# A change to a kernel

A Trainium2 kernel in raw Bass. Each change is traced through the code before it is run; then its result is given, and at the end why.

## The inputs

The reference program's inputs, by name, type and shape:

~~~text
L0_attn_hidden_states: float32 [1, 2048, 256]
L0_attn_q_w: float32 [256, 256]
L0_attn_q_b: float32 [256]
L0_attn_k_w: float32 [256, 256]
L0_attn_k_b: float32 [256]
L0_attn_v_w: float32 [256, 256]
L0_attn_v_b: float32 [256]
L0_attn_o_w: float32 [256, 256]
L0_attn_o_b: float32 [256]
L0_ffn_w_gate: float32 [256, 1024]
L0_ffn_w_up: float32 [256, 1024]
L0_ffn_w_down: float32 [1024, 256]
L1_attn_Wq: float32 [256, 2048]
L1_attn_bq: float32 [2048]
L1_attn_Wk: float32 [256, 2048]
L1_attn_bk: float32 [2048]
L1_attn_Wv: float32 [256, 2048]
L1_attn_bv: float32 [2048]
L1_attn_Wo: float32 [2048, 256]
L1_attn_bo: float32 [256]
L1_ffn_Wg: float32 [16, 256]
L1_ffn_W1: float32 [16, 176, 256]
L1_ffn_W3: float32 [16, 176, 256]
L1_ffn_W2: float32 [16, 256, 176]
L1_ffn_Ws1: float32 [352, 256]
L1_ffn_Ws3: float32 [352, 256]
L1_ffn_Ws2: float32 [256, 352]
~~~

## The kernel

This version passes the check below. Parts that the changes do not touch are left out, as marked.

~~~python
from contextlib import ExitStack
import concourse.bass as bass
from concourse import mybir
F32 = mybir.dt.float32
FR = mybir.dt.float32r
BF16 = mybir.dt.bfloat16
ALU = mybir.AluOpType
ACT = mybir.ActivationFunctionType
AX = mybir.AxisListType
P = 128
T = 2048
D = 256
KT = D // P
NT = T // P
CH = 512
NCH = T // CH
TC = CH // P
# ... lines 18 to 27 left out
NH = 16
HD = 128
# ... lines 30 to 32 left out
FROM = 1
E = 16
INTER1 = 176
SHARED = 352
ROWS = E * INTER1 + SHARED
NI1 = -(-ROWS // P)
GT = 5
NG = NI1 // GT
GW = 3 * D
GCOLS = GT * (GW + P)
SEMS = {
    "a": ("xn_rdy xT_ps xh_rdy xl_rdy q_ps kv_ps qs_rdy kvs_rdy vh_rdy vl_rdy rel_rdy mn_rdy ex_rdy "
          "f_rdy f_hi f_lo kva_ps kva_add gu_ps th_rdy s_rdy h_rdy ab_rdy win_rdy cnt_rdy hm_rdy "
# ... lines 46 to 54 stand in the diff
    with ExitStack() as top:
        def sem(name):
            return top.enter_context(nc.semaphore(name))
        def sbuf(stack, name, shape, dt):
            return stack.enter_context(nc.sbuf_tensor(name, shape, dt))
        sems = {f"{k}_{s}": sem(f"{k}_{s}") for k, names in SEMS.items() for s in names}
        acc = sbuf(top, "acc", [P, NT, D], F32)
        xTh = sbuf(top, "xTh", [P, KT, T], FR)
        xTl = sbuf(top, "xTl", [P, KT, T], FR)
        ident = sbuf(top, "ident", [P, P], F32)
        cb = sbuf(top, "cb", [P, NT, E + 1], F32)
        ps = top.enter_context(nc.psum_tensor("ps", [P, 8, CH], F32))
        mv = sbuf(top, "mv", [P, NT, 2], F32)
        rstd = sbuf(top, "rstd", [P, NT], F32)
        layer0(nc, top, d, acc, xTh, xTl, ident, ps, mv, rstd, sem, sems, sbuf)
        route(nc, d, acc, xTh, xTl, ident, cb, ps, mv, rstd, sem, sems, sbuf)
        attention(nc, d, acc, xTh, xTl, ident, ps, sem, sems, sbuf)
        experts(nc, d, acc, xTh, xTl, ident, cb, ps, sem, sems, sbuf)
        stored = sem("stored")
        with nc.Block() as block:
            @block.sync
            def _(sp):
                sp.dma_start(out[0].rearrange("(t p) d -> p t d", p=P), acc[:]).then_inc(stored, 16)
                sp.wait_ge(stored, 16)
def layer0(nc, top, d, acc, xTh, xTl, ident, ps, mv, rstd, sem, sems, sbuf):
    with ExitStack() as st:
# ... lines 81 to 93 left out
        with ExitStack() as s0:
            stg = sbuf(s0, "stg", [P, 2, STG], F32)
            bst = sbuf(s0, "bst", [P, NT, 6], F32)
            with nc.Block() as block:
                @block.sync
                def _(sp):
# ... lines 100 to 102 left out
                    for k in range(W0_COLS // STG):
                        if k >= 2:
                            sp.wait_ge(w_hi, k - 1)
                            sp.wait_ge(w_lo, k - 1)
                        sp.dma_start(stg[:, k % 2, :], d["w0"][:, k * STG:(k + 1) * STG]).then_inc(w_in[k % 2], 16)
                    sp.dma_start(ident[:], d["ident"]).then_inc(c_in, 16)
                    sp.dma_start(bd[:], d["bd"]).then_inc(c_in, 16)
                    sp.dma_start(bqc[:], d["bq0"]).then_inc(c_in, 16)
                    sp.dma_start(bkv[:], d["bkv0"].partition_broadcast(P)).then_inc(c_in, 16)
                    sp.dma_start(bo[:], d["bo0"].partition_broadcast(P)).then_inc(c_in, 16)
                    sp.wait_ge(c_in, 80)
# ... lines 114 to 145 left out
PARTS = ((0, 0), (0, 1), (1, 0))
def layer0_chunks(nc, d, acc, qfh, qfl, ident, ps, mv, rstd, wh, wl, bqc, bkv, kvacc, vh, vl, sems, sbuf):
    with ExitStack() as st:
# ... lines 149 to 179 left out
        with nc.Block() as block:
            @block.tensor
            def _(pe):
                with pe.Fori(0, NCH) as n:
# ... lines 184 to 210 left out
                    def gate_up(i):
                        bank = 2 + 2 * (i % 3)
# ... lines 213 to 310 left out
            def _(dve):
                with dve.Fori(0, NCH) as n:
# ... lines 313 to 339 left out
                    for i in range(NI0):
                        s = i // 4
                        u = n * NI0 + i
                        bank = 2 + 2 * (i % 3)
# ... lines 344 to 469 left out
def route(nc, d, acc, xTh, xTl, ident, cb, ps, mv, rstd, sem, sems, sbuf):
    G = 4
    with ExitStack() as st:
        wg = sbuf(st, "wg", [P, KT, E], F32)
# ... lines 474 to 492 left out
        with nc.Block() as block:
# ... lines 494 to 532 left out
            def _(pool):
                pool.memset(cb[:, :, E:E + 1], 1.0)
                pool.wait_ge(wg_in, FROM + 48)
                with pool.Fori(0, NCH) as n:
                    pool.wait_ge(xn_rdy, FROM + n * TC + TC)
                    a = acc[:, bass.ds(n * TC, TC), :]
                    nc.gpsimd.tensor_tensor(a, a, bo[:].unsqueeze(1).broadcast_to([P, TC, D]), ALU.add).then_inc(bo_add, 1)
            @block.vector
            def _(dve):
                dve.wait_ge(wg_hi, FROM + 1)
                nc.vector.tensor_tensor(wgl[:], wg[:], wgh[:].bitcast(F32), ALU.subtract).then_inc(wg_lo, 1)
                with dve.Fori(0, NCH) as n:
                    dve.wait_ge(xT_ps, FROM + n * KT)
                    for j in range(TC):
                        t = n * TC + j
                        nc.vector.tensor_scalar(xn[:, j, :], acc[:, bass.ds(t, 1), :].rearrange("p a b -> p (a b)"),
                                                mv[:, bass.ds(t, 1), 0:1].rearrange("p a b -> p (a b)"), rstd[:, bass.ds(t, 1)],
                                                ALU.subtract, ALU.mult).then_inc(xn_rdy, 1)
                    dve.wait_ge(xs_lo, FROM + n)
                    for kt in range(KT):
                        dve.wait_ge(xc_hi, FROM + n * KT + kt + 1)
                        nc.vector.tensor_tensor(xcl[:, kt, :], ps[:, kt, :], xch[:, kt, :].bitcast(F32), ALU.subtract).then_inc(xc_lo, 1)
                    dve.wait_ge(xc_lo, FROM + n * KT + KT)
                    nc.vector.tensor_copy(xTl[:, :, bass.ds(n * CH, CH)], xcl[:].bitcast(F32)).then_inc(xs_lo, 1)
                    nc.vector.tensor_copy(xTh[:, :, bass.ds(n * CH, CH)], xch[:].bitcast(F32)).then_inc(xs_hi, 1)
                    lg = ps[:, 2, 0:TC * E].rearrange("p (t e) -> p t e", t=TC)
                    V = 16
                    def step(k, ins):
                        ins.then_inc(v_rdy, 1)
                        dve.wait_ge(v_rdy, FROM + n * V + k)
                    dve.wait_ge(lg_ps, FROM + n + 1)
                    step(1, nc.vector.tensor_reduce(m1[:], lg, AX.X, ALU.max))
                    nc.vector.tensor_tensor(ex[:], lg, m1[:].unsqueeze(2).broadcast_to([P, TC, E]), ALU.subtract).then_inc(mx_rdy, 1)
                    dve.wait_ge(ex_rdy, FROM + n + 1)
# ... lines 567 to 593 left out
                    step(15, nc.vector.tensor_tensor(e0, e0, e1, ALU.add))
                    step(16, nc.vector.tensor_reduce(rk[:], e0, AX.X, ALU.add))
                    nc.vector.scalar_tensor_tensor(cb[:, bass.ds(n * TC, TC), 0:E], rk[:], 4.0, sc[:], ALU.is_lt, ALU.mult)
def attention(nc, d, acc, xTh, xTl, ident, ps, sem, sems, sbuf):
    NP = (T * NH) // (NH * P)
    TILE = [NP - 1 - p for p in range(NP)]
    CK = [-(-(t + 1) // TC) for t in TILE]
    PR = [-(-c // 2) for c in CK]
    cumc = [sum(CK[:i]) for i in range(NP + 1)]
# ... lines 603 to 608 stand in the diff
    AT = {4: 0, 5: 1, 6: 2, 7: 3, 8: 4, 9: 5, 10: 6, 11: 7, 12: 8, 13: 9, 14: 10}
    QAT = {1: 1, 2: 2, 3: 3}
# ... lines 611 to 617 stand in the diff
        wkh = sbuf(st, "wkh", [P, WKV], FR)
# ... lines 619 to 625 stand in the diff
        kTl = sbuf(st, "kTl", [P, T], FR)
        v2 = sbuf(st, "v2", [P, NT, 2, HD], FR)
        qs = sbuf(st, "qs", [P, T], F32)
# ... lines 629 to 656 stand in the diff
        def pair(p, q):
            return min(2 * CH, (TILE[p] + 1) * P - q * 2 * CH)
        def group(p, c):
            return min(TC, TILE[p] + 1 - c * TC)
        def chunks(p):
# ... lines 662 to 667 stand in the diff
                sp.dma_start(kst[:], d["wkv1"][:, 0, :]).then_inc(k_in, 16)
                for k in range(KT):
# ... lines 670 to 681 stand in the diff
                    sp.dma_start(ost[:], d["wo1"][:, bass.ds(h, 1), :].rearrange("p a b -> p (a b)")).then_inc(o_in, 16)
            @block.tensor
            def _(pe):
                def unit(k, g):
                    kind, r, bank = UNITS[k]
                    if k == 0:
                        pe.wait_ge(wk_hi, FROM + g + 1)
                        pe.wait_ge(wk_lo, FROM + g + 1)
                    if kind == "q" and r == 0:
                        pe.wait_ge(xq_rdy, FROM + 2 * g + 2)
                    for e in range(k - 1, -1, -1):
                        if UNITS[e][2] == bank:
                            if UNITS[e][0] == "q":
                                pe.wait_ge(q_rdy, FROM + 4 * g + QN[e] + 1)
                            else:
                                pe.wait_ge(pj_rd, FROM + 8 * g + KN[e] + 1)
# ... lines 698 to 714 left out
                    m.then_inc(pj_ps, 1)
                def qk(p, c):
                    w = scores(p, c)
                    i = TILE[p]
                    last = c == CK[p] - 1
# ... lines 720 to 724 left out
                    if c % 2 == 0:
                        m.then_inc(s_ps, 1)
                def turn(p, k, h):
                    c = chunks(p)[k]
                    n = cumc[p] + k
                    pe.wait_ge(pt_lo, FROM + h * NC + n - 1)
                    if n == 0:
                        pe.wait_ge(pj_rd, FROM + 8 * h + 8)
                    pe.wait_ge(ex_rdy, FROM + h * NPR + pexp(p, c))
                    for j in range(group(p, c)):
# ... lines 735 to 769 stand in the diff
                    pe.wait_ge(q_lo, FROM + 4 * h + 1)
                    pe.wait_ge(pj_rd, FROM + 8 * h + 6)
                    for c in chunks(0):
                        if c == 1:
                            pe.wait_ge(pj_rd, FROM + 8 * h + 7)
                        qk(0, c)
# ... lines 776 to 796 stand in the diff
                    for k in range(4):
# ... lines 798 to 807 stand in the diff
                        unit(AT[i], h + 1)
                pe.wait_ge(wq_lo, FROM + KT)
                pe.wait_ge(b_bf, FROM + 2)
                for k in range(UN - 1):
                    unit(k, 0)
                head(0, True, False)
# ... lines 814 to 844 stand in the diff
                    c = chunks(p)[k]
# ... lines 846 to 853 stand in the diff
                    if q == PR[p] - 1:
                        act.wait_ge(nb_rdy, FROM + h * NP + p + 1)
                        act.wait_ge(T_ps, FROM + h * NC + (cumc[p - 1] if p else 0))
                        act.wait_ge(rs_rdy, FROM + h * NP + max(p - 1, 0))
                    nc.scalar.activation(pr[:, p % 2, q * 2 * CH:q * 2 * CH + w],
# ... lines 859 to 899 stand in the diff
                        wk_split(h + 1)
                    if i in AT and not last:
                        unit_hi(AT[i], h + 1)
                    if i == QNEXT and not last:
                        q_split(h + 1, 0)
# ... lines 905 to 911 stand in the diff
                for k in range(UN - 1):
                    unit_hi(k, 0)
                q_split(0, 0)
                for i in range(NP):
                    step(i, 0, True, False)
# ... lines 917 to 971 stand in the diff
                    kind, r, bank = UNITS[k]
                    if kind == "q":
                        dve.wait_ge(pj_ps, FROM + g * UN + k + 1)
                        dve.wait_ge(q_lo, FROM + 4 * g)
                        nc.vector.tensor_tensor(qs[:].rearrange("p (t c) -> p c t", c=QC)[:, r * TC:(r + 1) * TC, :],
                                                ps[:, bank, :].rearrange("p (c t) -> p c t", c=TC),
# ... lines 978 to 991 stand in the diff
                    nc.vector.tensor_tensor(qTl[:, c], qs[:, c], qTh[:, c].bitcast(F32), ALU.subtract).then_inc(q_lo, 1)
                def maximum(p, q, h):
                    dve.wait_ge(s_ps, FROM + h * NPR + cump[p] + PR[p] - q)
                    nc.vector.tensor_reduce(mx[:, p % 2, q:q + 1], ps[:, 2 * q:2 * q + 2, :].rearrange("p a b -> p (a b)")[:, 0:pair(p, q)],
                                            AX.X, ALU.max).then_inc(mx_s, 1)
                def bias(p, h):
                    dve.wait_ge(mx_s, FROM + h * NPR + cump[p + 1])
                    if PR[p] == 2:
                        nc.vector.tensor_scalar(nb[:, p % 2:p % 2 + 1], mx[:, p % 2, 0:1], mx[:, p % 2, 1:2], -SCALE,
                                                ALU.max, ALU.mult).then_inc(nb_rdy, 1)
                    else:
                        nc.vector.tensor_scalar(nb[:, p % 2:p % 2 + 1], mx[:, p % 2, 0:1], -SCALE, None, ALU.mult).then_inc(nb_rdy, 1)
                def lo(p, k, h):
                    c = chunks(p)[k]
# ... lines 1006 to 1013 stand in the diff
                    src = rs[:, q % 2, 0:1]
# ... lines 1015 to 1038 stand in the diff
                        lo(i, k, h)
                    if b < NP:
# ... lines 1041 to 1046 stand in the diff
                        unit_lo(AT[i], h + 1)
                    if i == QNEXT and not last:
                        q_split(h + 1, 0)
                def head(h, first, last):
                    maximum(0, 1, h)
                    maximum(0, 0, h)
                    bias(0, h)
                    for i in range(NP):
                        step(i, h, first, last)
# ... lines 1056 to 1062 stand in the diff
                head(0, True, False)
                with dve.Fori(1, NH - 1) as h:
                    head(h, False, False)
# ... lines 1066 to 1073 stand in the diff
    W1, W3, W2, SEL = 0, KT * P, 2 * KT * P, GW
    TWC = GW + P
    LAG = 2
    with ExitStack() as st:
        wst = sbuf(st, "est", [P, GT, TWC], F32)
        wh = sbuf(st, "ewh", [P, GT, TWC], FR)
        wl = sbuf(st, "ewl", [P, GT, TWC], FR)
        cT32 = sbuf(st, "cT32", [P, TC, P], F32)
        cTh = sbuf(st, "cTh", [P, T], FR)
        cTl = sbuf(st, "cTl", [P, T], FR)
# ... lines 1084 to 1088 left out
        (cp, cT_ps, ct_hi, ct_lo, w_in, w_hi, w_lo, g_ps, u_ps, c_ps, th_rdy, s_rdy, h_rdy, hc_rdy, h_hi, h_lo, y_ps, y_add) = [
            sems["e_" + s] for s in SEMS["e"]]
        with nc.Block() as block:
            @block.sync
            def _(sp):
                sp.dma_start(wst[:], d["wexp"][:, 0:GT, :]).then_inc(w_in, 16)
                with sp.Fori(1, NG) as g:
                    sp.wait_ge(w_hi, FROM + g * GT)
                    sp.wait_ge(w_lo, FROM + g * GT)
                    sp.dma_start(wst[:], d["wexp"][:, bass.ds(g * GT, GT), :]).then_inc(w_in, 16)
            @block.tensor
            def _(pe):
# ... lines 1101 to 1108 left out
                with pe.Fori(0, NG) as g:
                    def up(u):
# ... lines 1111 to 1118 left out
                        bank = 3 * (u % 2)
# ... lines 1120 to 1131 left out
                    def down(u):
                        ch, k = divmod(u, GT)
                        pe.wait_ge(h_lo, FROM + g * U + u + 1)
                        if k == 0:
                            pe.wait_ge(y_add, FROM + g * NCH + ch)
                        for t in range(TC):
                            for i, (a, b) in enumerate(PARTS):
                                m = nc.tensor.matmul(ps[:, 6 + t // 2, (t % 2) * D:(t % 2 + 1) * D],
                                                     hp[a][:, u % RING, t * P:(t + 1) * P], w[b][:, k, W2:W2 + D],
                                                     start=k == 0 and i == 0 and t % 2 == 0, stop=k == GT - 1 and i == 2,
                                                     skip_group_check=True)
# ... lines 1143 to 1149 left out
            def _(act):
# ... lines 1151 to 1153 left out
                with act.Fori(0, NG) as g:
# ... lines 1155 to 1158 left out
                    def split(u):
                        act.wait_ge(hc_rdy, FROM + g * U + u + 1)
                        if u >= RING:
                            act.wait_ge(y_ps, FROM + g * U + u - RING + 1)
                        nc.scalar.activation(hh[:, u % RING, :], h32[:, u % 3, :], ACT.Copy).then_inc(h_hi, 1)
# ... lines 1164 to 1171 left out
            def _(pool):
                with pool.Fori(0, NG) as g:
                    for u in range(U):
                        pool.wait_ge(h_hi, FROM + g * U + u + 1)
                        nc.gpsimd.tensor_tensor(hl[:, u % RING, :], h32[:, u % 3, :], hh[:, u % RING, :].bitcast(F32),
                                                ALU.subtract).then_inc(h_lo, 1)
            @block.vector
            def _(dve):
                nc.vector.memset(cT32[:], 0.0).then_inc(cp, 1)
                dve.wait_ge(cp, FROM + 1)
                for n in range(NCH):
# ... lines 1183 to 1186 left out
                    nc.vector.tensor_tensor(cTl[:, n * CH:(n + 1) * CH], ps[:, 0, :], cTh[:, n * CH:(n + 1) * CH].bitcast(F32),
                                            ALU.subtract).then_inc(ct_lo, 1)
                with dve.Fori(0, NG) as g:
                    for k in range(GT):
                        dve.wait_ge(w_hi, FROM + g * GT + k + 1)
                        nc.vector.tensor_tensor(wl[:, k, :], wst[:, k, :], wh[:, k, :].bitcast(F32), ALU.subtract).then_inc(w_lo, 1)
                    for u in range(U):
                        n = g * U + u
                        ch, k = divmod(u, GT)
                        bank = 3 * (u % 2)
# ... lines 1197 to 1199 left out
                        nc.vector.scalar_tensor_tensor(t, t, 1.0, ps[:, bank, :], ALU.add, ALU.mult).then_inc(s_rdy, 1)
# ... lines 1201 to 1203 left out
                        nc.vector.scalar_tensor_tensor(h, t, 0.5, ps[:, bank + 1, :], ALU.mult, ALU.mult).then_inc(h_rdy, 1)
                        dve.wait_ge(h_rdy, FROM + n + 1)
                        dve.wait_ge(c_ps, FROM + n + 1)
                        nc.vector.tensor_tensor(h, h, ps[:, bank + 2, :], ALU.mult).then_inc(hc_rdy, 1)
                        def add(chunk):
                            a = acc[:, chunk * TC:(chunk + 1) * TC, :].rearrange("p a b -> p (a b)")
                            dve.wait_ge(y_ps, FROM + g * U + (chunk + 1) * GT)
                            dve.wait_ge(y_add, FROM + g * NCH + chunk)
                            nc.vector.tensor_tensor(a, a, ps[:, 6:8, :].rearrange("p a b -> p (a b)"), ALU.add).then_inc(y_add, 1)
# ... lines 1213 to 1217 left out
def kernel(**inputs):
# ... lines 1219 to 1222 left out
    def rows(w):
        return w.reshape(-1, P, w.shape[1]).transpose(1, 0, 2)
    gate = g["L0_ffn_w_gate"].reshape(KT, P, SG, P, 4).transpose(1, 2, 4, 0, 3)
    up = g["L0_ffn_w_up"].reshape(KT, P, SG, P, 4).transpose(1, 2, 4, 0, 3)
    down = g["L0_ffn_w_down"].reshape(SG, P, 4, D).transpose(1, 0, 2, 3)
    w0 = np.concatenate([
        rows(g["L0_attn_q_w"].T).reshape(P, -1), rows(g["L0_attn_o_w"].T).reshape(P, -1),
        np.concatenate([rows(g["L0_attn_k_w"].T), rows(g["L0_attn_v_w"].T)], 2).reshape(P, -1),
        np.stack([gate, up], 3).reshape(P, -1), down.reshape(P, -1)], 1)
# ... lines 1232 to 1238 stand in the diff
    def units(routed, shared):
        return np.concatenate([routed.reshape(-1, D), shared, zero], 0)
    w1 = units(g["L1_ffn_W1"], g["L1_ffn_Ws1"]).reshape(NI1, P, KT, P).transpose(3, 0, 2, 1)
    w3 = units(g["L1_ffn_W3"], g["L1_ffn_Ws3"]).reshape(NI1, P, KT, P).transpose(3, 0, 2, 1)
    w2 = units(g["L1_ffn_W2"].transpose(0, 2, 1), g["L1_ffn_Ws2"].T).reshape(NI1, P, D).transpose(1, 0, 2)
    owner = np.minimum(np.arange(ROWS) // INTER1, E)
    sel = np.zeros((P, NI1 * P), np.float32)
    sel[owner, np.arange(ROWS)] = 1.0
    wexp = np.concatenate([w1.reshape(P, NI1, -1), w3.reshape(P, NI1, -1), w2, sel.reshape(P, NI1, P)], 2)
    i = np.arange(P)
    data = {
# ... lines 1250 to 1256 stand in the diff
    }
    nc = bacc.Bacc("TRN2", target_bir_lowering=False, num_devices=1)
    arrays, aps = {}, {}
    for name, a in data.items():
        a = np.ascontiguousarray(a)
        arrays["in_" + name] = a
        aps[name] = nc.dram_tensor("in_" + name, a.shape, mybir.dt.from_np(a.dtype), kind="ExternalInput").ap()
    out = nc.dram_tensor("out", _OUTS[0][0], F32, kind="ExternalOutput").ap()
    build(nc, aps, out)
    r = run_bass_kernel_spmd(nc, [arrays], core_ids=[0])
    return r.results[0]["out"]
~~~

## The check

Each version is built for the chip and then run in the instruction-level simulator with its race detector on. The run must end, and the outputs must be finite and agree with the reference within bounds. A version can fail by a data race, a semaphore race, a deadlock, NaN or inf, wrong values, a read of memory that it has not written, or a refusal by the build. The simulator fills memory that was never written with NaN and refuses most reads of bytes that still belong to an earlier tile.

## Change 1, to the kernel above

~~~diff
--- before.py
+++ after.py
@@ -46,9 +46,8 @@
           "hs_hi hs_lo y_ps y_add").split(),
     "b": "kz_rdy kz_hi kz_lo nd_ps den_rdy rec_rdy at_rdy at_hi at_lo o_ps o_add ob_add bs_rdy ag_rdy sd".split(),
     "r": "wg_in wg_hi wg_lo xn_rdy xT_ps xc_hi xc_lo xs_hi xs_lo lg_ps mx_rdy ex_rdy v_rdy c_rdy bo_add".split(),
-    "t": ("wq_in wq_hi wq_lo k_in o_in wk_hi wk_lo wo_hi wo_lo xq_rdy pj_ps q_rdy q_hi q_lo pj_hi pj_rd s_ps mx_s "
-          "nb_rdy ex_rdy rsum rs_rdy T_ps pt_hi pt_lo pv_ps ov_rdy o_rdy oT_ps o_hi o_lo y_ps yb_rdy y_add b_in "
-          "b_bf bk_rdy bv_rdy").split(),
+    "t": ("wq_in wq_hi wq_lo k_in o_in wk_hi wk_lo wo_hi wo_lo xq_rdy pj_ps q_rdy q_hi q_lo k_hi pj_rd v_hi v_lo s_ps mx_s "
+          "nb_rdy ex_rdy rsum rs_rdy T_ps pt_hi pt_lo pv_ps o_hi o_lo y_ps y_add b_in b_bf bk_rdy bv_rdy").split(),
     "e": ("cp cT_ps ct_hi ct_lo w_in w_hi w_lo g_ps u_ps c_ps th_rdy s_rdy h_rdy hc_rdy h_hi h_lo y_ps y_add").split(),
 }
 def build(nc, d, out):
@@ -603,6 +602,9 @@
     cump = [sum(PR[:i]) for i in range(NP + 1)]
     NC, NPR = cumc[NP], cump[NP]
     TWO = sum(p == 2 for p in PR)
+    NPA = NP // 2
+    cumv = [sum(CK[0:2 * m:2]) for m in range(NPA + 1)]
+    NPV = cumv[NPA]
     UNITS = [("k", 3, 3), ("v", 3, 3), ("q", 0, 3), ("k", 2, 3), ("q", 1, 3), ("v", 2, 2),
              ("q", 2, 3), ("k", 1, 2), ("q", 3, 3), ("v", 1, 2), ("k", 0, 1), ("v", 0, 4)]
     UN = len(UNITS)
@@ -611,7 +613,7 @@
     QNEXT = 13
     QN = [sum(u[0] == "q" for u in UNITS[:k]) for k in range(UN + 1)]
     KN = [sum(u[0] != "q" for u in UNITS[:k]) for k in range(UN + 1)]
-    WKV, RING = 2 * KT * HD, 3
+    WKV = 2 * KT * HD
     with ExitStack() as st:
         wqh = sbuf(st, "wqh", [P, KT, QC * HD], FR)
         wql = sbuf(st, "wql", [P, KT, QC * HD], FR)
@@ -619,7 +621,7 @@
         wkl = sbuf(st, "wkl", [P, WKV], FR)
         woh = sbuf(st, "woh", [P, D], FR)
         wol = sbuf(st, "wol", [P, D], FR)
-        kst = sbuf(st, "kst", [P, WKV], F32)
+        kst = sbuf(st, "kst", [P, WKV + HD], F32)
         ost = sbuf(st, "ost", [P, D], F32)
         xq = sbuf(st, "xq", [P, 2, KT, P], FR)
         kTh = sbuf(st, "kTh", [P, T], FR)
@@ -629,28 +631,26 @@
         qTh = sbuf(st, "qTh", [P, T], FR)
         qTl = sbuf(st, "qTl", [P, T], FR)
         pr = sbuf(st, "pr", [P, 2, T], F32)
-        pth = sbuf(st, "pth", [P, RING, TC, P], FR)
-        ptl = sbuf(st, "ptl", [P, RING, TC, P], FR)
-        ob = sbuf(st, "ob", [P, 2, 2 * HD], F32)
-        o32 = sbuf(st, "o32", [P, 2, HD], F32)
-        oTh = sbuf(st, "oTh", [P, P], FR)
-        oTl = sbuf(st, "oTl", [P, P], FR)
-        yb = sbuf(st, "yb", [P, 2, D], F32)
+        pth = sbuf(st, "pth", [P, NT, 2, P], FR)
+        ptl = sbuf(st, "ptl", [P, NT, 2, P], FR)
+        oTh = sbuf(st, "oTh", [P, 2 * P], FR)
+        oTl = sbuf(st, "oTl", [P, 2 * P], FR)
+        vs = sbuf(st, "vs", [P, CH], F32)
+        bvb = sbuf(st, "bvb", [P, HD], F32)
         bq = sbuf(st, "bq", [P, QC], F32)
         bk = sbuf(st, "bk", [P, NH], F32)
-        bv = sbuf(st, "bv", [P, NH], F32)
-        bh = sbuf(st, "bh", [P, 2], F32)
+        bh = sbuf(st, "bh", [P, 1], F32)
         cz = sbuf(st, "cz", [P, P], F32)
         czb = sbuf(st, "czb", [P, P], BF16)
         idb = sbuf(st, "idb", [P, P], BF16)
         mx = sbuf(st, "mx", [P, 2, 2], F32)
         nb = sbuf(st, "nb", [P, 2], F32)
         rs = sbuf(st, "rs", [P, 2, 2], F32)
-        ri = sbuf(st, "ri", [P, 2], F32)
+        ri = sbuf(st, "ri", [P, 4], F32)
         wq, wk, wo, x = (wqh, wql), (wkh, wkl), (woh, wol), (xTh, xTl)
-        kT, qT, oT = (kTh, kTl), (qTh, qTl), (oTh, oTl)
-        (wq_in, wq_hi, wq_lo, k_in, o_in, wk_hi, wk_lo, wo_hi, wo_lo, xq_rdy, pj_ps, q_rdy, q_hi, q_lo, pj_hi, pj_rd, s_ps, mx_s,
-         nb_rdy, ex_rdy, rsum, rs_rdy, T_ps, pt_hi, pt_lo, pv_ps, ov_rdy, o_rdy, oT_ps, o_hi, o_lo, y_ps, yb_rdy, y_add, b_in,
+        kT, qT, oT, pt = (kTh, kTl), (qTh, qTl), (oTh, oTl), (pth, ptl)
+        (wq_in, wq_hi, wq_lo, k_in, o_in, wk_hi, wk_lo, wo_hi, wo_lo, xq_rdy, pj_ps, q_rdy, q_hi, q_lo, k_hi, pj_rd, v_hi, v_lo,
+         s_ps, mx_s, nb_rdy, ex_rdy, rsum, rs_rdy, T_ps, pt_hi, pt_lo, pv_ps, o_hi, o_lo, y_ps, y_add, b_in,
          b_bf, bk_rdy, bv_rdy) = [sems["t_" + s] for s in SEMS["t"]]
         def scores(p, c):
             return min(CH, (TILE[p] + 1) * P - c * CH)
@@ -662,6 +662,20 @@
             return list(range(CK[p] - 1, -1, -1))
         def pexp(p, c):
             return (cump[p] if p >= 0 else cump[NP + p] - NPR) + PR[p] - c // 2
+        def ready(i, first):
+            m = i // 2 - 1 if i % 2 == 0 else (i - 3) // 2
+            if m < 0 and first:
+                return None, []
+            ks = (0, 1) if i % 2 == 0 else (2, 3)
+            return m, [k for k in ks if k < CK[2 * (m % NPA)]]
+        def done(i, first):
+            m = (i - 3) // 2
+            return m if i % 2 == 1 and not (m < 0 and first) else None
+        def reader(p, c):
+            for m in range(p // 2 - 1, -1, -1):
+                if CK[2 * m] > c:
+                    return cumv[m] + CK[2 * m] - c
+            return 0
         with nc.Block() as block:
             @block.sync
             def _(sp):
@@ -670,12 +684,12 @@
                     sp.dma_start(pr[:, k, :], d["wq"][:, k * T:(k + 1) * T]).then_inc(wq_in, 16)
                 sp.dma_start(bq[:], d["bq1"]).then_inc(b_in, 16)
                 sp.dma_start(bk[:], d["bk1"]).then_inc(b_in, 16)
-                sp.dma_start(bv[:], d["bv1"]).then_inc(b_in, 16)
                 sp.dma_start(cz[:], d["causal"]).then_inc(b_in, 16)
                 sp.dma_start(ost[:], d["wo1"][:, 0, :]).then_inc(o_in, 16)
                 with sp.Fori(1, NH) as h:
                     sp.wait_ge(wk_hi, FROM + h)
                     sp.wait_ge(wk_lo, FROM + h)
+                    sp.wait_ge(bv_rdy, FROM + h)
                     sp.dma_start(kst[:], d["wkv1"][:, bass.ds(h, 1), :].rearrange("p a b -> p (a b)")).then_inc(k_in, 16)
                     sp.wait_ge(wo_hi, FROM + h)
                     sp.wait_ge(wo_lo, FROM + h)
@@ -735,35 +749,32 @@
                         t = c * TC + j
                         m = nc.tensor.transpose(ps[:, 4 + n % 2, j * P:(j + 1) * P], pr[:, p % 2, t * P:(t + 1) * P], ident[:])
                     m.then_inc(T_ps, 1)
-                def pv(p, k, h):
-                    q = p % NP
-                    c = chunks(q)[k]
-                    n = cumc[q] + k
-                    off = h * NC + (0 if p >= 0 else -NC)
+                def pv(m, k, h):
+                    A = 2 * (m % NPA)
+                    c = chunks(A)[k]
                     if k == 0:
-                        pe.wait_ge(ov_rdy, FROM + h * NP + p)
-                    if p == 0 and c == 0:
-                        pe.wait_ge(pj_rd, FROM + 8 * h + 8)
-                    pe.wait_ge(pt_lo, FROM + off + n + 1)
-                    for j in range(group(q, c)):
+                        pe.wait_ge(o_lo, FROM + h * NPA + m)
+                    if m == 0:
+                        pe.wait_ge(v_lo, FROM + 4 * h + 4 - c)
+                    pe.wait_ge(pt_lo, FROM + h * NC + (cumc[A + 1] if m >= 0 else cumc[A + 1] - NC) + k + 1)
+                    for j in range(group(A, c)):
                         t = c * TC + j
-                        nc.tensor.matmul(ps[:, 6, 0:2 * HD], pth[:, n % RING, j, :], v2[:, t, :, :].rearrange("p a b -> p (a b)"),
-                                         start=k == 0 and j == 0, stop=False, skip_group_check=True)
-                        m = nc.tensor.matmul(ps[:, 6, 0:HD], ptl[:, n % RING, j, :], v2[:, t, 0, :],
-                                             start=False, stop=c == 0 and j == group(q, c) - 1, skip_group_check=True)
-                    m.then_inc(pv_ps, 1)
-                def out_turn(f, h):
-                    pe.wait_ge(o_rdy, FROM + h * NP + f + 1)
-                    pe.wait_ge(yb_rdy, FROM + h * NP + f)
-                    nc.tensor.transpose(ps[:, 7, 0:P], o32[:, f % 2, :], ident[:]).then_inc(oT_ps, 1)
-                def project(f, h):
-                    if f == 0:
+                        n = 2 * P if t <= TILE[A + 1] else P
+                        for e, (s, w) in enumerate(PARTS):
+                            q = nc.tensor.matmul(ps[:, 6, 0:n], v2[:, t, s, :], pt[w][:, t, :, :].rearrange("p a b -> p (a b)")[:, 0:n],
+                                                 start=k == 0 and j == 0 and e == 0,
+                                                 stop=c == 0 and j == group(A, c) - 1 and e == 2, skip_group_check=True)
+                    q.then_inc(pv_ps, 1)
+                def project(m, h):
+                    if m == 0:
                         pe.wait_ge(wo_hi, FROM + h + 1)
                         pe.wait_ge(wo_lo, FROM + h + 1)
-                    pe.wait_ge(o_lo, FROM + h * NP + f + 1)
-                    for k, (s, w) in enumerate(PARTS):
-                        m = nc.tensor.matmul(ps[:, 7, 0:D], oT[s][:], wo[w][:], start=k == 0, stop=k == 2)
-                    m.then_inc(y_ps, 1)
+                    pe.wait_ge(o_lo, FROM + h * NPA + m + 1)
+                    pe.wait_ge(y_add, FROM + h * NP + 2 * m)
+                    for e in range(2):
+                        for k, (s, w) in enumerate(PARTS):
+                            q = nc.tensor.matmul(ps[:, 7, e * D:(e + 1) * D], oT[s][:, e * P:(e + 1) * P], wo[w][:], start=k == 0, stop=k == 2)
+                    q.then_inc(y_ps, 1)
                 def head(h, first, last):
                     pe.wait_ge(ex_rdy, FROM + h * NPR)
                     pe.wait_ge(q_hi, FROM + 4 * h + 1)
@@ -776,21 +787,20 @@
                     for i in range(NP):
                         step(i, h, first, last)
                 def step(i, h, first, last):
-                    a, f, b = i - 1, i - 2, i + 1
-                    if first:
-                        a, f = (x if x >= 0 else None for x in (a, f))
+                    a, b = i - 1, i + 1
+                    if first and a < 0:
+                        a = None
+                    m, pvs = ready(i, first)
                     ca = CK[a % NP] if a is not None else 0
                     sb_ = chunks(b) if b < NP else []
                     for k in range(2):
-                        if k < ca:
-                            pv(a, k, h)
+                        if k < len(pvs):
+                            pv(m, pvs[k], h)
                         if k + 2 < ca:
                             turn(a, k + 2, h)
                     if i == 0:
                         pe.wait_ge(pt_lo, FROM + h * NC)
                         unit(UN - 1, h)
-                    if f is not None:
-                        out_turn(f, h)
                     if b < NP and b % TC == 0:
                         pe.wait_ge(q_hi, FROM + 4 * h + b // TC + 1)
                         pe.wait_ge(q_lo, FROM + 4 * h + b // TC + 1)
@@ -798,10 +808,9 @@
                         if k < len(sb_):
                             pe.wait_ge(ex_rdy, FROM + h * NPR + pexp(i, sb_[k]))
                             qk(b, sb_[k])
-                        if k < 2 and k + 2 < ca:
-                            pv(a, k + 2, h)
-                        if k in (1, 2) and i < NP and k - 1 < CK[i]:
+                        if k in (1, 2) and k - 1 < CK[i]:
                             turn(i, k - 1, h)
+                    f = done(i, first)
                     if f is not None:
                         project(f, h)
                     if i in AT and not last:
@@ -814,31 +823,26 @@
                 with pe.Fori(1, NH - 1) as h:
                     head(h, False, False)
                 head(NH - 1, False, True)
-                h = NH - 1
-                out_turn(NP - 2, h)
-                pv(NP - 1, 0, h)
-                project(NP - 2, h)
-                out_turn(NP - 1, h)
-                project(NP - 1, h)
+                pv(NPA - 1, 0, NH - 1)
+                project(NPA - 1, NH - 1)
             @block.scalar
             def _(act):
                 def unit_hi(k, g):
                     kind, r, bank = UNITS[k]
-                    if kind == "q":
-                        return
-                    act.wait_ge(pj_ps, FROM + g * UN + k + 1)
                     if kind == "k":
-                        nc.scalar.activation(kTh[:, r * CH:(r + 1) * CH], ps[:, bank, :], ACT.Identity, bias=bh[:, 0:1]).then_inc(pj_hi, 1)
-                    else:
-                        nc.scalar.activation(v2[:, r * TC:(r + 1) * TC, 0, :], ps[:, bank, :].rearrange("p (t e) -> p t e", t=TC),
-                                             ACT.Copy).then_inc(pj_hi, 1)
+                        act.wait_ge(pj_ps, FROM + g * UN + k + 1)
+                        nc.scalar.activation(kTh[:, r * CH:(r + 1) * CH], ps[:, bank, :], ACT.Identity, bias=bh[:, 0:1]).then_inc(k_hi, 1)
+                    if kind == "v":
+                        act.wait_ge(pj_rd, FROM + 8 * g + KN[k] + 1)
+                        nc.scalar.activation(v2[:, r * TC:(r + 1) * TC, 0, :], vs[:].rearrange("p (t e) -> p t e", t=TC),
+                                             ACT.Copy).then_inc(v_hi, 1)
                 def q_split(g, n):
                     act.wait_ge(q_rdy, FROM + 4 * g + 4)
                     c = slice((3 - n) * CH, (4 - n) * CH)
                     nc.scalar.activation(qTh[:, c], qs[:, c], ACT.Copy).then_inc(q_hi, 1)
                 def wk_split(g):
                     act.wait_ge(k_in, FROM + 16 * g + 16)
-                    nc.scalar.activation(wkh[:], kst[:], ACT.Copy).then_inc(wk_hi, 1)
+                    nc.scalar.activation(wkh[:], kst[:, 0:WKV], ACT.Copy).then_inc(wk_hi, 1)
                     nc.scalar.activation(bh[:, 0:1], bk[:, bass.ds(g, 1)], ACT.Copy).then_inc(bk_rdy, 1)
                     act.wait_ge(bk_rdy, FROM + g + 1)
                 def hi(p, k, h):
@@ -846,8 +850,9 @@
                     n = cumc[p] + k
                     w = group(p, c)
                     act.wait_ge(T_ps, FROM + h * NC + n + 1)
-                    act.wait_ge(pv_ps, FROM + h * NC + max(n - RING + 1, 0))
-                    nc.scalar.activation(pth[:, n % RING, 0:w, :], ps[:, 4 + n % 2, 0:w * P].rearrange("p (t e) -> p t e", t=w),
+                    if p % 2 == 0:
+                        act.wait_ge(pv_ps, FROM + h * NPV + reader(p, c))
+                    nc.scalar.activation(pth[:, c * TC:c * TC + w, p % 2, :], ps[:, 4 + n % 2, 0:w * P].rearrange("p (t e) -> p t e", t=w),
                                          ACT.Copy).then_inc(pt_hi, 1)
                 def exps(p, q, h):
                     w = pair(p, q)
@@ -859,41 +864,30 @@
                                          ps[:, 2 * q:2 * q + 2, :].rearrange("p a b -> p (a b)")[:, 0:w], ACT.Exp,
                                          bias=nb[:, p % 2:p % 2 + 1], scale=SCALE,
                                          accum_out=rs[:, p % 2, q:q + 1]).then_inc(ex_rdy, 1)
-                def out_hi(f, h):
-                    act.wait_ge(oT_ps, FROM + h * NP + f + 1)
-                    nc.scalar.activation(oTh[:], ps[:, 7, 0:P], ACT.Identity, bias=bh[:, 1:2]).then_inc(o_hi, 1)
-                def pv_out(a, h):
-                    act.wait_ge(pv_ps, FROM + h * NC + (cumc[a + 1] if a >= 0 else 0))
-                    act.wait_ge(rs_rdy, FROM + h * NP + a + 1)
-                    nc.scalar.activation(ob[:, a % 2, :], ps[:, 6, 0:2 * HD], ACT.Copy, scale=ri[:, a % 2:a % 2 + 1]).then_inc(ov_rdy, 1)
-                def y_out(f, h):
-                    act.wait_ge(y_ps, FROM + h * NP + f + 1)
-                    nc.scalar.activation(yb[:, f % 2, :], ps[:, 7, 0:D], ACT.Copy).then_inc(yb_rdy, 1)
+                def out_hi(m, h):
+                    act.wait_ge(pv_ps, FROM + h * NPV + (cumv[m + 1] if m >= 0 else 0))
+                    act.wait_ge(y_ps, FROM + h * NPA + m)
+                    nc.scalar.activation(oTh[:], ps[:, 6, 0:2 * P], ACT.Copy).then_inc(o_hi, 1)
                 def step(i, h, first, last):
-                    a, f = i - 1, i - 2
-                    if first:
-                        a, f = (x if x >= 0 else None for x in (a, f))
+                    a = i - 1
+                    if first and a < 0:
+                        a = None
                     ca = CK[a % NP] if a is not None else 0
                     if i == 0:
                         unit_hi(UN - 1, h)
                     exps(i, PR[i] - 1, h)
                     if i == 2:
-                        nc.scalar.activation(bh[:, 1:2], bv[:, bass.ds(h, 1)], ACT.Copy).then_inc(bv_rdy, 1)
-                        act.wait_ge(bv_rdy, FROM + h + 1)
+                        act.wait_ge(y_ps, FROM + h * NPA)
                         act.wait_ge(o_in, FROM + 16 * h + 16)
                         nc.scalar.activation(woh[:], ost[:], ACT.Copy).then_inc(wo_hi, 1)
                     for k in range(2, ca):
                         hi(a, k, h)
-                    if f is not None:
-                        out_hi(f, h)
+                    if done(i, first) is not None:
+                        out_hi(done(i, first), h)
                     if PR[i] == 2:
                         exps(i, 0, h)
                     for k in range(min(2, CK[i])):
                         hi(i, k, h)
-                    if a is not None:
-                        pv_out(a, h)
-                    if f is not None:
-                        y_out(f, h)
                     if i in QAT:
                         q_split(h, QAT[i])
                     if i == 2 and not last:
@@ -905,7 +899,7 @@
                 for k in range(KT):
                     act.wait_ge(wq_in, FROM + 32)
                     nc.scalar.activation(wqh[:, k, :], pr[:, k, :], ACT.Copy).then_inc(wq_hi, 1)
-                act.wait_ge(b_in, FROM + 64)
+                act.wait_ge(b_in, FROM + 48)
                 nc.scalar.activation(czb[:], cz[:], ACT.Copy).then_inc(b_bf, 1)
                 nc.scalar.activation(idb[:], ident[:], ACT.Copy).then_inc(b_bf, 1)
                 wk_split(0)
@@ -917,55 +911,44 @@
                 with act.Fori(1, NH - 1) as h:
                     for i in range(NP):
                         step(i, h, False, False)
-                h = NH - 1
                 for i in range(NP):
-                    step(i, h, False, True)
-                out_hi(NP - 2, h)
-                pv_out(NP - 1, h)
-                y_out(NP - 2, h)
-                out_hi(NP - 1, h)
-                y_out(NP - 1, h)
+                    step(i, NH - 1, False, True)
+                out_hi(NPA - 1, NH - 1)
             @block.gpsimd
             def _(pool):
                 def wk_split(g):
                     pool.wait_ge(wk_hi, FROM + g + 1)
-                    nc.gpsimd.tensor_tensor(wkl[:], kst[:], wkh[:].bitcast(F32), ALU.subtract).then_inc(wk_lo, 1)
+                    pool.wait_ge(pj_rd, FROM + 8 * g)
+                    nc.gpsimd.tensor_tensor(wkl[:], kst[:, 0:WKV], wkh[:].bitcast(F32), ALU.subtract).then_inc(wk_lo, 1)
+                    nc.gpsimd.tensor_copy(bvb[:], kst[:, WKV:WKV + HD]).then_inc(bv_rdy, 1)
                     for b in range(2):
                         nc.gpsimd.tensor_copy(xq[:, b, :, :], x[b][:, :, bass.ds(g * P, P)].bitcast(F32)).then_inc(xq_rdy, 1)
-                def join(a, h):
-                    pool.wait_ge(ov_rdy, FROM + h * NP + a + 1)
-                    pool.wait_ge(oT_ps, FROM + h * NP + a - 1)
-                    nc.gpsimd.tensor_tensor(o32[:, a % 2, :], ob[:, a % 2, 0:HD], ob[:, a % 2, HD:2 * HD], ALU.add).then_inc(o_rdy, 1)
-                def add(f, h):
-                    t = TILE[f % NP]
-                    pool.wait_ge(yb_rdy, FROM + h * NP + f + 1)
-                    pool.wait_ge(y_add, FROM + h * NP + f)
-                    nc.gpsimd.tensor_tensor(acc[:, t, :], acc[:, t, :], yb[:, f % 2, :], ALU.add).then_inc(y_add, 1)
-                def step(i, h, first, last):
-                    a, f = i - 1, i - 2
-                    if first:
-                        a, f = (x if x >= 0 else None for x in (a, f))
+                def unit_lo(k, g):
+                    kind, r, bank = UNITS[k]
+                    if kind == "v":
+                        pool.wait_ge(v_hi, FROM + 4 * g + 4 - r)
+                        nc.gpsimd.tensor_tensor(v2[:, r * TC:(r + 1) * TC, 1, :], vs[:].rearrange("p (t e) -> p t e", t=TC),
+                                                v2[:, r * TC:(r + 1) * TC, 0, :].bitcast(F32), ALU.subtract).then_inc(v_lo, 1)
+                def step(i, h, last):
+                    if i == 0:
+                        unit_lo(UN - 1, h)
                     if i == 2:
                         pool.wait_ge(wo_hi, FROM + h + 1)
                         nc.gpsimd.tensor_tensor(wol[:], ost[:], woh[:].bitcast(F32), ALU.subtract).then_inc(wo_lo, 1)
-                    if a is not None:
-                        join(a, h)
-                    if f is not None:
-                        add(f, h)
                     if i == 2 and not last:
                         wk_split(h + 1)
+                    if i in AT and not last:
+                        unit_lo(AT[i], h + 1)
                 wk_split(0)
+                for k in range(UN - 1):
+                    unit_lo(k, 0)
                 for i in range(NP):
-                    step(i, 0, True, False)
+                    step(i, 0, False)
                 with pool.Fori(1, NH - 1) as h:
                     for i in range(NP):
-                        step(i, h, False, False)
-                h = NH - 1
+                        step(i, h, False)
                 for i in range(NP):
-                    step(i, h, False, True)
-                join(NP - 1, h)
-                add(NP - 2, h)
-                add(NP - 1, h)
+                    step(i, NH - 1, True)
             @block.vector
             def _(dve):
                 def unit_lo(k, g):
@@ -978,14 +961,17 @@
                                                 bq[:, r * TC:(r + 1) * TC].unsqueeze(2).broadcast_to([P, TC, P]),
                                                 ALU.add).then_inc(q_rdy, 1)
                         return
-                    dve.wait_ge(pj_hi, FROM + g * 8 + KN[k] + 1)
                     if kind == "k":
+                        dve.wait_ge(k_hi, FROM + g * 4 + 4 - r)
                         s = slice(r * CH, (r + 1) * CH)
                         nc.vector.scalar_tensor_tensor(kTl[:, s], ps[:, bank, :], bh[:, 0:1], kTh[:, s].bitcast(F32),
                                                        ALU.add, ALU.subtract).then_inc(pj_rd, 1)
                     else:
-                        nc.vector.tensor_tensor(v2[:, r * TC:(r + 1) * TC, 1, :], ps[:, bank, :].rearrange("p (t e) -> p t e", t=TC),
-                                                v2[:, r * TC:(r + 1) * TC, 0, :].bitcast(F32), ALU.subtract).then_inc(pj_rd, 1)
+                        dve.wait_ge(pj_ps, FROM + g * UN + k + 1)
+                        dve.wait_ge(bv_rdy, FROM + g + 1)
+                        dve.wait_ge(v_lo, FROM + g * 4 + 3 - r)
+                        nc.vector.tensor_tensor(vs[:].rearrange("p (t e) -> p t e", t=TC), ps[:, bank, :].rearrange("p (t e) -> p t e", t=TC),
+                                                bvb[:].unsqueeze(1).broadcast_to([P, TC, HD]), ALU.add).then_inc(pj_rd, 1)
                 def q_split(g, n):
                     c = slice((3 - n) * CH, (4 - n) * CH)
                     dve.wait_ge(q_hi, FROM + 4 * g + n + 1)
@@ -1006,8 +992,9 @@
                     n = cumc[p] + k
                     w = group(p, c)
                     dve.wait_ge(pt_hi, FROM + h * NC + n + 1)
-                    nc.vector.tensor_tensor(ptl[:, n % RING, 0:w, :], ps[:, 4 + n % 2, 0:w * P].rearrange("p (t e) -> p t e", t=w),
-                                            pth[:, n % RING, 0:w, :].bitcast(F32), ALU.subtract).then_inc(pt_lo, 1)
+                    s = slice(c * TC, c * TC + w)
+                    nc.vector.tensor_tensor(ptl[:, s, p % 2, :], ps[:, 4 + n % 2, 0:w * P].rearrange("p (t e) -> p t e", t=w),
+                                            pth[:, s, p % 2, :].bitcast(F32), ALU.subtract).then_inc(pt_lo, 1)
                 def row_sum(a, h):
                     q = a % NP
                     dve.wait_ge(ex_rdy, FROM + h * NPR + (cump[a + 1] if a >= 0 else 0))
@@ -1015,24 +1002,32 @@
                     if PR[q] == 2:
                         nc.vector.tensor_tensor(src, src, rs[:, q % 2, 1:2], ALU.add).then_inc(rsum, 1)
                         dve.wait_ge(rsum, FROM + h * TWO + q + 1)
-                    nc.vector.reciprocal(ri[:, q % 2:q % 2 + 1], src).then_inc(rs_rdy, 1)
-                def out_lo(f, h):
-                    dve.wait_ge(o_hi, FROM + h * NP + f + 1)
-                    nc.vector.scalar_tensor_tensor(oTl[:], ps[:, 7, 0:P], bh[:, 1:2], oTh[:].bitcast(F32),
-                                                   ALU.add, ALU.subtract).then_inc(o_lo, 1)
+                    nc.vector.reciprocal(ri[:, q % 4:q % 4 + 1], src).then_inc(rs_rdy, 1)
+                def out_lo(m, h):
+                    dve.wait_ge(o_hi, FROM + h * NPA + m + 1)
+                    nc.vector.tensor_tensor(oTl[:], ps[:, 6, 0:2 * P], oTh[:].bitcast(F32), ALU.subtract).then_inc(o_lo, 1)
+                def add(f, h):
+                    q = f % NP
+                    t = TILE[q]
+                    dve.wait_ge(y_ps, FROM + h * NPA + f // 2 + 1)
+                    dve.wait_ge(rs_rdy, FROM + h * NP + f + 1)
+                    dve.wait_ge(y_add, FROM + h * NP + max(f - 1, 0) if f >= 0 else FROM + h * NP + f - 1)
+                    nc.vector.scalar_tensor_tensor(acc[:, t, :], ps[:, 7, (f % 2) * D:(f % 2 + 1) * D], ri[:, q % 4:q % 4 + 1],
+                                                   acc[:, t, :], ALU.mult, ALU.add).then_inc(y_add, 1)
                 def step(i, h, first, last):
-                    a, f, b = i - 1, i - 2, i + 1
-                    if first:
-                        a, f = (x if x >= 0 else None for x in (a, f))
+                    a, b = i - 1, i + 1
+                    if first and a < 0:
+                        a = None
                     ca = CK[a % NP] if a is not None else 0
+                    m = done(i, first)
                     if i == 0:
                         unit_lo(UN - 1, h)
                     if a is not None:
                         row_sum(a, h)
                     for k in range(2, ca):
                         lo(a, k, h)
-                    if f is not None:
-                        out_lo(f, h)
+                    if m is not None:
+                        out_lo(m, h)
                     if b < NP:
                         maximum(b, PR[b] - 1, h)
                     for k in range(min(2, CK[i])):
@@ -1041,6 +1036,9 @@
                         if PR[b] == 2:
                             maximum(b, 0, h)
                         bias(b, h)
+                    if m is not None:
+                        add(2 * m, h)
+                        add(2 * m + 1, h)
                     if i in QAT:
                         q_split(h, QAT[i])
                     if i in AT and not last:
@@ -1056,7 +1054,7 @@
                 for k in range(KT):
                     dve.wait_ge(wq_hi, FROM + k + 1)
                     nc.vector.tensor_tensor(wql[:, k, :], pr[:, k, :], wqh[:, k, :].bitcast(F32), ALU.subtract).then_inc(wq_lo, 1)
-                dve.wait_ge(b_in, FROM + 64)
+                dve.wait_ge(b_in, FROM + 48)
                 for k in range(UN - 1):
                     unit_lo(k, 0)
                 q_split(0, 0)
@@ -1066,8 +1064,9 @@
                 head(NH - 1, False, True)
                 h = NH - 1
                 row_sum(NP - 1, h)
-                out_lo(NP - 2, h)
-                out_lo(NP - 1, h)
+                out_lo(NPA - 1, h)
+                add(NP - 2, h)
+                add(NP - 1, h)
 def experts(nc, d, acc, xTh, xTl, ident, cb, ps, sem, sems, sbuf):
     RING = 3
     U = NCH * GT
@@ -1232,7 +1231,8 @@
     wk = rows(g["L1_attn_Wk"]).reshape(P, KT, NH, HD).transpose(0, 2, 1, 3)
     wv = rows(g["L1_attn_Wv"]).reshape(P, KT, NH, HD).transpose(0, 2, 1, 3)
     wo = g["L1_attn_Wo"].reshape(NH, HD, D).transpose(1, 0, 2)
-    wkv = np.concatenate([wk.reshape(P, NH, -1), wv.reshape(P, NH, -1)], 2)
+    bv = np.broadcast_to(g["L1_attn_bv"].reshape(1, NH, HD), (P, NH, HD))
+    wkv = np.concatenate([wk.reshape(P, NH, -1), wv.reshape(P, NH, -1), bv], 2)
     wq = rows(g["L1_attn_Wq"]).reshape(P, -1)
     pad = NI1 * P - ROWS
     zero = np.zeros((pad, D), g["L1_ffn_W1"].dtype)
@@ -1250,7 +1250,7 @@
         "x": g["L0_attn_hidden_states"], "w0": w0, "bq0": g["L0_attn_q_b"].reshape(KT, P).T,
         "bkv0": np.concatenate([g["L0_attn_k_b"], g["L0_attn_v_b"]]), "bo0": g["L0_attn_o_b"],
         "wq": wq, "wkv1": wkv, "wo1": wo, "bq1": g["L1_attn_bq"].reshape(QC, HD).T, "bk1": g["L1_attn_bk"].reshape(NH, HD).T,
-        "bv1": g["L1_attn_bv"].reshape(NH, HD).T, "bo1": g["L1_attn_bo"], "wg": rows(g["L1_ffn_Wg"].T), "wexp": wexp,
+        "bo1": g["L1_attn_bo"], "wg": rows(g["L1_ffn_Wg"].T), "wexp": wexp,
         "ident": np.eye(P, dtype=np.float32), "bd": (i[:, None] // 16 == i[None, :] // 16).astype(np.float32),
         "causal": np.where(i[None, :] > i[:, None], np.float32(NEG), np.float32(0.0)),
         "tie": (i[None, :E] < i[:E, None]).astype(np.float32).reshape(-1),
~~~

### Trace

1. The hunks, in order.
- SEMS "t": drops pj_hi, ov_rdy, o_rdy, oT_ps, yb_rdy; adds k_hi, v_hi, v_lo.
- Constants NPA, cumv, NPV.
- kst gains HD columns; pth/ptl become `[P, NT, 2, P]`; oTh/oTl double; vs and bvb are new; ob, o32, yb, bv go; ri has 4 columns.
- Helpers ready, done, reader.
- SP: one DMA fewer, and a wait on bv_rdy.
- PE: pv yields the transposed output of a tile pair in bank 6; project fills both halves of bank 7.
- ACT: v high part comes from vs, hi waits on reader, out_hi reads bank 6.
- Pool: bvb and v low part; acc adds removed.
- DVE: vs, out_lo, and add into acc scaled by ri.
- Host: bv is appended to wkv1.

2. Constants: NP=16, CK = 4×4, 4×3, 4×2, 4×1, NC=40, NPR=24, NPA=8, cumv=[0,4,8,11,14,16,18,19,20], NPV=20. The new SEMS string and unpack tuple list the same names in the same order. b_in now has bq, bk and causal: 48, as both waits ask. wkv1 rows are 512+128=640, the kst width.

3. Is there space? Bytes per partition. Top: acc 16384, xTh/xTl 32768, ident 512, cb 1088, mv 128, rstd 64 = 50944. Attention, with QC·HD=2048: wq pair 32768, wk pair 4096, wo pair 2048, kst 2560, ost 1024, xq 2048, kT pair 16384, v2 16384, qs 8192, qT pair 16384, pr 16384, pt pair 32768, oT pair 2048, vs 2048, bvb 512, cz 512, czb and idb 512, smalls 188 = 156860. Together 207804, against 208 KiB = 212992 after the descriptor scratch in the Trainium skill's SBUF page. The margin is about 5,000 bytes. Whether left-out layer0 lines allocate on `top` cannot be seen; the printed sum fits.

4. Is pv arithmetic right? lhsT is v2 [keys, hd], rhs is pt [keys, 2·128 queries], so the output is [hd, queries], what project needs as lhsT. m=0: A=0, TILE 15 and 14; c=3, t=12 uses n=256 with start; t=15 > 14 uses n=128, parity 0 only. m=7: A=14, t=0 uses 256 with start, t=1 uses 128. The start matmul always spans 256 columns, because c·TC ≤ TILE[A+1] (12≤14, 12≤12, 0≤0). One start per bank group; no bits are cleared midway. In bank 7 the second start clears bits, but the PSUM page says data stays, and the first half is already complete.

5. Does pv read finished pt? Pair m, chunk k waits for `cumc[A + 1] + k + 1`. pt_lo counts in n order, so both A and A+1 are covered. For m=-1 the value is h·40+39-40+0+1 = h·40, the last lo of the previous head. Correct.

6. Can hi overwrite pt before PE has read it? `reader(p, c)`: p=2, c=3 gives 0+4-3=1, the first pv of pair 0. p=4, c=1 gives 4+4-1=7, pv(1,2). p=8, c=0 gives 8+3-0=11, pv(3,2). p=0 waits for h·20, the whole previous head. Odd p has no wait, but ACT already waited on the same c in hi(p-1), and CK of a pair is equal. ptl writes follow pt_hi. This closes.

7. Do those waits lock up? ACT step 4, hi(4,1) waits for pv(1,2), which PE issues first in step 5. PE leaves step 4 needing exps(4,0), which ACT does before hi(4,1); turn(4,1) needs pt_lo 16, lo of p≤3; unit 0 needs the step 2 weight split. pv(1,2) needs pt_lo 15, from lo(3,2), before lo(4,1). Progress exists. Step 8: hi(8,1) needs pv(3,2), first in PE step 9. Unit 4 on bank 3 needs unit 3 read, DVE step 7. hi(12,0) needs pv(5,1), step 12. No cycle on the printed lines.

8. Bank 6: pv(m,0) waits o_lo ≥ 8h+m, after ACT and DVE read the previous pair; DVE reads after o_hi. oTh is rewritten after y_ps ≥ 8h+m, that is after project(m-1). Pair -1 in step 0, out_hi(-1) in step 1, project(-1) with o_lo 8h: counts match.

9. Bank 7 and acc: project(m) waits y_add ≥ 16h+2m, all earlier adds. add(2m) waits y_ps 8h+m+1. PE project in odd step i follows turns whose lo run before add on DVE. For f=-2, -1 the waits are y_ps 8h, rs_rdy 16h-1 and 16h, y_add 16h-3 and 16h-2, all reachable. acc of one tile is touched every 16 adds, so the y_add wait covers the earlier write.

10. ri: pair m uses slots 2m%4 and (2m+1)%4 in step 2m+3; row_sum(2m+4), same slot, runs in step 2m+5, after the `bias` of step 2m+4 has waited on `mx_s` for a DVE reduce issued after those adds. Four slots suffice. scalar_tensor_tensor has one PSUM tensor input, legal.

11. vs and v2: DVE writes vs after v_lo ≥ 4g+3-r, so after Pool read it, itself after v_hi. ACT waits pj_rd 8g+KN+1, matching 2, 4, 6, 8. Could v2 for head h+1 overwrite values pv still needs? r=3 is unit 1, step 5; its last reader is pair 1, c=3, step 4. r=2, step 9, reader pair 3 at step 8. r=1, step 13, reader pair 5 at step 12. r=0, next step 0, after pv(-1). The TensorE page says matmuls complete in program order, so pj_ps covers the earlier read. First reads wait v_lo ≥ 4h+4-c.

12. Removed joins on Pool also ordered xq and wkl rewrites. Now wk_split(h+1) waits pj_rd 8(h+1), after unit 11 is read, so PE has finished with xq and wkl, and DVE with bvb. ACT waited for the same count in unit_hi(11) before touching wkh and bh. kst reload waits bv_rdy ≥ h, the count after split h-1.

13. wo: ACT waits y_ps ≥ 8h in step 2; project(-1) runs in PE step 1, then project(0) in step 3 waits wo_hi. Pool writes wol after wo_hi. Tail: pv(7,0), out_hi, row_sum, out_lo, project, adds 14 and 15; each has its producer.

14. Bias: softmax weights sum to one after scaling by ri, so adding bv to v equals adding it to the output. Maths holds.

15. No fault stands. The riskiest access is hi rewriting pt under PE, closed by `act.wait_ge(pv_ps, FROM + h * NPV + reader(p, c))`; the remaining doubt is the narrow space margin and the left-out lines. The forecast is a pass.

Verdict before the run: it passes the check (chance of passing: 85 in 100).

### Result

The version passed the check.

## Why change 1 passed

A near version failed with a data race:

~~~text
PsumBankConflict: PSUM bank conflict (core 0): DVE READ(ps) and the earlier PE WRITE(ps) both use PSUM bank 7, partitions 0-31, and nothing orders them: the earlier instruction is PE instruction #1694 and engine DVE is only synchronized with PE instructions through #1691.
Prior Instruction I-2247 :  PE Matmult out=[dt.float32@ps_set+3840:[[4096, 128], [1, 256]]] in=[dt.float32r@woh_set:[[256, 128], [1, 256]], dt.float32r@oTl_set+128:[[256, 128], [1, 128]]] start_tensor_calc=False stop_tensor_calc=True tile_size=(128, 128) tile_position=(0, 0)  update:S[t_y_ps]++1
[cut]
~~~

From that version to this one:

~~~diff
--- before.py
+++ after.py
@@ -775,5 +775,5 @@
                         for k, (s, w) in enumerate(PARTS):
                             q = nc.tensor.matmul(ps[:, 7, e * D:(e + 1) * D], oT[s][:, e * P:(e + 1) * P], wo[w][:], start=k == 0, stop=k == 2)
-                        q.then_inc(y_ps, 1)
+                    q.then_inc(y_ps, 1)
                 def head(h, first, last):
                     pe.wait_ge(ex_rdy, FROM + h * NPR)
@@ -867,5 +867,5 @@
                 def out_hi(m, h):
                     act.wait_ge(pv_ps, FROM + h * NPV + (cumv[m + 1] if m >= 0 else 0))
-                    act.wait_ge(y_ps, FROM + h * NP + 2 * m)
+                    act.wait_ge(y_ps, FROM + h * NPA + m)
                     nc.scalar.activation(oTh[:], ps[:, 6, 0:2 * P], ACT.Copy).then_inc(o_hi, 1)
                 def step(i, h, first, last):
@@ -878,5 +878,5 @@
                     exps(i, PR[i] - 1, h)
                     if i == 2:
-                        act.wait_ge(y_ps, FROM + h * NP)
+                        act.wait_ge(y_ps, FROM + h * NPA)
                         act.wait_ge(o_in, FROM + 16 * h + 16)
                         nc.scalar.activation(woh[:], ost[:], ACT.Copy).then_inc(wo_hi, 1)
@@ -1010,5 +1010,5 @@
                     q = f % NP
                     t = TILE[q]
-                    dve.wait_ge(y_ps, FROM + h * NP + f + 1)
+                    dve.wait_ge(y_ps, FROM + h * NPA + f // 2 + 1)
                     dve.wait_ge(rs_rdy, FROM + h * NP + f + 1)
                     dve.wait_ge(y_add, FROM + h * NP + max(f - 1, 0) if f >= 0 else FROM + h * NP + f - 1)
~~~

The easiest break is bank 7. `project` writes both 256-column halves of it, and `add` on DVE reads one half at a time. This version increments once, after the `e` loop: `q.then_inc(y_ps, 1)`. `add` waits `y_ps` at `FROM + h * NPA + f // 2 + 1`, with `NPA` as the per-head count, so both adds of a pair start only after all six matmuls. In the other direction, `pe.wait_ge(y_add, FROM + h * NP + 2 * m)` holds the next pair back until the earlier adds are done.

The near version incremented after each half, and `add` waited for `f + 1`. The message names PE #1694, which writes at `ps_set+3840` = 7·512 + 256 from `woh_set` and `oTl_set+128`. That is the last matmul of the second half. DVE was synchronized only through #1691, three matmuls earlier, the end of the first half. The DVE read is likely `add(2 * m)`, which the message does not print in full. The columns are disjoint, but the message applies its rule by bank and partitions. The Trainium skill's PSUM page says the same for the chip: two engines in one bank and quadrant collide, whatever the address. A chip run of either version is not run.

The trace in hindsight. The forecast was right. Step 9 decided it: it counted `add(2m)` waiting for `y_ps` 8h+m+1 and `project(m)` waiting for `y_add`. It did not say that the single increment follows both halves, which is what keeps DVE out of bank 7 while PE writes it, and step 15 named the pt overwrite as riskiest instead.

Step 6 is false in "p=8, c=0 gives 8+3-0=11": `reader` takes `cumv[3]` = 11, so the value is 11+3-0 = 14, which is indeed the count after pv(3,2). The conclusion stands.

The pass settles the space margin that step 15 left open with the left-out lines.

To carry over. When a kernel fills one PSUM bank in parts with matmuls and another engine reads it part by part in the same quadrant, check that the increment the reader waits for follows the last write to that bank, not merely the write to the columns read, unless the matmuls that write the later parts wait for that read.
